# A change to a kernel

A Trainium2 kernel in Tile for eight cores. Each change is traced through the code before it is run; then its result is given, and at the end why.

## The inputs

From the reference program:

~~~python
kernel_name = 'mk_seq_preln_d1_jaxref_r8_a25577'
_drawn_inputs = setup_float32
def setup_float32(seed: int=0):
    np.random.seed(seed)
    _w = jnp.asarray
    def _L0_attn_setup():
        import jax, jax.numpy as jnp
        import numpy as np
        import math
        D_MODEL = 256
        N_HEADS = 16
        D_HEAD = 128
        BATCH = 2
        SEQ = 256
        key = jax.random.key(0)
        ks = jax.random.split(key, 5)
        std = 0.02
        x = jax.random.normal(ks[0], (BATCH, SEQ, D_MODEL), dtype=jnp.float32)
        W_Q = std * jax.random.normal(ks[1], (N_HEADS, D_HEAD, D_MODEL), dtype=jnp.float32)
        W_K = std * jax.random.normal(ks[2], (N_HEADS, D_HEAD, D_MODEL), dtype=jnp.float32)
        W_V = std * jax.random.normal(ks[3], (N_HEADS, D_HEAD, D_MODEL), dtype=jnp.float32)
        W_O = std * jax.random.normal(ks[4], (N_HEADS, D_MODEL, D_HEAD), dtype=jnp.float32)
        return {'x': x, 'W_Q': W_Q, 'W_K': W_K, 'W_V': W_V, 'W_O': W_O}
    _L0_attn_in = _L0_attn_setup()
    def _L0_ffn_setup():
        import jax, jax.numpy as jnp
        import numpy as np
        LN_EPS = 1e-05
        Q_EPS = 1e-05
        def ternary_quantize(w):
            scale = jnp.mean(jnp.abs(w))
            return jnp.clip(jnp.round(w / (scale + Q_EPS)), -1.0, 1.0)
        def layernorm(x, gamma, beta):
            mu = jnp.mean(x, axis=-1, keepdims=True)
            var = jnp.mean(jnp.square(x - mu), axis=-1, keepdims=True)
            return (x - mu) * jax.lax.rsqrt(var + LN_EPS) * gamma + beta
        key = jax.random.key(0)
        k_x, k_w = jax.random.split(key)
        B, S, D_IN, D_OUT = (4, 256, 256, 256)
        x = jax.random.normal(k_x, (B, S, D_IN), dtype=jnp.float32)
        std = np.sqrt(2.0 / D_OUT).astype(np.float32)
        weight = jax.random.normal(k_w, (D_OUT, D_IN), dtype=jnp.float32) * std
        bias = jnp.zeros((D_OUT,), dtype=jnp.float32)
        ln_gamma = jnp.ones((D_IN,), dtype=jnp.float32)
        ln_beta = jnp.zeros((D_IN,), dtype=jnp.float32)
        return {'x': x, 'weight': weight, 'bias': bias, 'ln_gamma': ln_gamma, 'ln_beta': ln_beta}
    _L0_ffn_in = _L0_ffn_setup()
    _d = {'L0_attn_x': _L0_attn_in['x'], 'L0_attn_W_Q': _L0_attn_in['W_Q'], 'L0_attn_W_K': _L0_attn_in['W_K'], 'L0_attn_W_V': _L0_attn_in['W_V'], 'L0_attn_W_O': _L0_attn_in['W_O'], 'L0_ffn_weight': _L0_ffn_in['weight'], 'L0_ffn_bias': _L0_ffn_in['bias'], 'L0_ffn_ln_gamma': _L0_ffn_in['ln_gamma'], 'L0_ffn_ln_beta': _L0_ffn_in['ln_beta']}
    _x0 = _d['L0_attn_x']
    _d['L0_attn_x'] = jax.random.normal(jax.random.fold_in(jax.random.key(0), 1), (2, 1024, 256), dtype=_x0.dtype)
    del _x0
    return _d
def setup_float32(seed=0):
    import zlib
    import numpy as np
    out = dict(_drawn_inputs(seed))
    spreads = {'L0_ffn_bias': (0.0, 0.8), 'L0_ffn_ln_gamma': (1.0, 0.2), 'L0_ffn_ln_beta': (0.0, 0.1)}
    factors = {'L0_attn_W_Q': 8.0, 'L0_attn_W_K': 8.0}
    for name, (base, spread) in spreads.items():
        noise = np.random.default_rng([zlib.crc32(name.encode()), seed]).standard_normal(out[name].shape)
        drawn = base * np.exp(spread * noise) if base else spread * noise
        out[name] = jnp.asarray(drawn.astype(out[name].dtype))
    for name, factor in factors.items():
        out[name] = (out[name] * factor).astype(out[name].dtype)
    return out
def setup_inputs():
    return {k: jnp.asarray(v).astype(jnp.bfloat16) for k, v in setup_float32(0).items()}
~~~

## The kernel

This version passes the check below.

~~~python
import concourse.bass as bass
import concourse.tile as tile
from concourse import mybir
from concourse.masks import make_identity
ACT = mybir.ActivationFunctionType
ALU = mybir.AluOpType
AX = mybir.AxisListType
BF = mybir.dt.bfloat16
F32 = mybir.dt.float32
SCALE = 128.0 ** -0.5
GROUPS = [list(range(8))]
VS = 130
def input_shard_spec():
    return {}
def kernel(tc, ins, outs):
    nc = tc.nc
    x = ins["L0_attn_x"]
    wq, wk, wv, wo = (ins["L0_attn_" + n] for n in ("W_Q", "W_K", "W_V", "W_O"))
    wf = ins["L0_ffn_weight"]
    out = outs[0]
    pid = nc.partition_id()
    b = pid // 4
    g = pid % 4
    with (
        tc.sbuf_pool(name="const", bufs=1) as cp,
        tc.sbuf_pool(name="work", bufs=2) as wp,
        tc.sbuf_pool(name="pt", bufs=6) as pp,
        tc.psum_pool(name="ps_s", bufs=2) as pss,
        tc.psum_pool(name="ps_z", bufs=2) as psz,
        tc.psum_pool(name="ps_m", bufs=2) as psm,
    ):
        xs = cp.tile([128, 8, 256], BF, name="xs")
        xr = x[:, :, :].rearrange("b (t p) d -> p (b t) d", p=128)
        for i in range(4):
            nc.sync.dma_start(out=xs[:, 2 * i:2 * i + 2, :], in_=xr[:, bass.ds(b * 8 + 2 * i, 2), :])
        wn = {}
        for n, w in (("k", wk), ("q", wq), ("v", wv)):
            t = cp.tile([128, 4, 256], BF, name="wn_" + n)
            nc.scalar.dma_start(out=t[:], in_=w[bass.ds(g * 4, 4), :, :].rearrange("h e d -> e h d"))
            wn[n] = t
        won = cp.tile([128, 4, 2, 128], BF, name="won")
        nc.scalar.dma_start(out=won[:], in_=wo[bass.ds(g * 4, 4), :, :].rearrange("h (m p) e -> p h m e", p=128))
        wfn = cp.tile([128, 2, 256], BF, name="wfn")
        nc.sync.dma_start(out=wfn[:], in_=wf[:, :].rearrange("(m p) i -> p m i", p=128))
        gam = cp.tile([128, 2], BF, name="gam")
        bet = cp.tile([128, 2], BF, name="bet")
        bia = cp.tile([1, 256], BF, name="bia")
        nc.sync.dma_start(out=gam[:], in_=ins["L0_ffn_ln_gamma"][:].rearrange("(m p) -> p m", p=128))
        nc.sync.dma_start(out=bet[:], in_=ins["L0_ffn_ln_beta"][:].rearrange("(m p) -> p m", p=128))
        nc.sync.dma_start(out=bia[:], in_=ins["L0_ffn_bias"][:].unsqueeze(0))
        xown = []
        for c in range(2):
            t = cp.tile([128, 256], BF, name=f"xown{c}")
            for bb in range(2):
                nc.sync.dma_start(out=t[bb * 64:(bb + 1) * 64, :], in_=x[bb, bass.ds(pid * 64 + c * 512, 64), :])
            xown.append(t)
        ident = cp.tile([128, 128], BF, name="ident")
        make_identity(nc, ident[:])
        ones = cp.tile([128, 128], BF, name="ones")
        nc.gpsimd.memset(ones[:], 1.0)
        ones32 = cp.tile([128, 128], F32, name="ones32")
        nc.gpsimd.memset(ones32[:], 1.0)
        ones_s = cp.tile([128, 1], BF, name="ones_s")
        nc.gpsimd.memset(ones_s[:], 1.0 / 256)
        nhalf = cp.tile([128, 2], F32, name="nhalf")
        nc.gpsimd.memset(nhalf[:], -0.5)
        cneg = cp.tile([128, 128], BF, name="cneg")
        nc.gpsimd.memset(cneg[:], -1.0 / 256)
        cdiag = cp.tile([128, 128], BF, name="cdiag")
        nc.vector.tensor_tensor(cdiag[:], ident[:], cneg[:], ALU.add)
        wT = {n: cp.tile([128, 2, 4, 128], BF, name="wT_" + n) for n in "kqv"}
        woT = cp.tile([128, 4, 2, 128], BF, name="woT")
        xnT = cp.tile([128, 2, 1024], BF, name="xnT")
        kT = cp.tile([128, 4, 1024], BF, name="kT")
        qT = cp.tile([128, 4, 1024], BF, name="qT")
        va = cp.tile([128, 8, 4, VS], BF, name="va")
        zT = cp.tile([128, 2, 4, 512], BF, name="zT")
        nc.gpsimd.memset(va[:, :, :, 128:129], 1.0)
        ev = [0]
        def evac(o, i):
            ev[0] += 1
            if ev[0] % 2:
                nc.vector.tensor_copy(o, i)
            else:
                nc.scalar.copy(o, i)
        def w_transpose(n):
            ps = psm.tile([128, 8, 128], BF, name="ps_t", tag="mm")
            for d in range(2):
                for h in range(4):
                    nc.tensor.transpose(ps[:, d * 4 + h, :], wn[n][:, h, d * 128:(d + 1) * 128], ident[:])
            evac(wT[n][:].rearrange("p d h e -> p (d h) e"), ps[:])
        def wo_transpose():
            ps = psm.tile([128, 8, 128], BF, name="ps_t", tag="mm")
            for h in range(4):
                for m in range(2):
                    nc.tensor.transpose(ps[:, h * 2 + m, :], won[:, h, m, :], ident[:])
            evac(woT[:].rearrange("p h m e -> p (h m) e"), ps[:])
        def ln_tiles(i):
            xn = wp.tile([128, 2, 256], BF, name="xn", bufs=3)
            st = wp.tile([128, 2, 6], F32, name="st", bufs=3)
            mv = wp.tile([128, 2, 2], F32, name="mv", bufs=3)
            rs = wp.tile([128, 2], F32, name="rs", bufs=3)
            nb = wp.tile([128, 2], F32, name="nb", bufs=3)
            for j in range(2):
                nc.vector.bn_stats(st[:, j, :], xs[:, 2 * i + j, :])
                nc.vector.bn_aggr(mv[:, j, :], st[:, j, :])
            nc.vector.tensor_scalar(nb[:], mv[:, :, 1], 1e-5, None, ALU.add)
            nc.gpsimd.tensor_tensor(rs[:], nb[:], nhalf[:], ALU.pow)
            nc.vector.scalar_tensor_tensor(nb[:], mv[:, :, 0], -1.0, rs[:], ALU.mult, ALU.mult)
            for j in range(2):
                nc.scalar.activation(xn[:, j, :], xs[:, 2 * i + j, :], ACT.Identity,
                                     bias=nb[:, j:j + 1], scale=rs[:, j:j + 1])
            ps = psm.tile([128, 2, 2, 128], BF, name="ps_x", tag="mm")
            for j in range(2):
                for d in range(2):
                    nc.tensor.transpose(ps[:, d, j, :], xn[:, j, d * 128:(d + 1) * 128], ident[:])
            nc.vector.tensor_copy(
                xnT[:, :, i * 256:(i + 1) * 256].rearrange("p d (j t) -> p d j t", j=2), ps[:])
        def proj(dst, wTt, h, hf):
            ps = psm.tile([128, 512], F32, name="ps_p", tag="mm")
            for d in range(2):
                nc.tensor.matmul(ps[:], wTt[:, d, h, :], xnT[:, d, hf * 512:(hf + 1) * 512],
                                 start=(d == 0), stop=(d == 1))
            evac(dst[:, h, hf * 512:(hf + 1) * 512], ps[:])
        def vproj(t):
            ps = psm.tile([128, 4, 128], F32, name="ps_v", tag="mm")
            for d in range(2):
                nc.tensor.matmul(ps[:].rearrange("p h e -> p (h e)"), xnT[:, d, t * 128:(t + 1) * 128],
                                 wT["v"][:, d, :, :].rearrange("p h e -> p (h e)"),
                                 start=(d == 0), stop=(d == 1))
            evac(va[:, t, :, 0:128], ps[:])
        PAIRS = {1: [(0, 1), (2, 3), (4, 5), (6, 7)], 0: [(0, 1), (2, 3)]}
        def scores(h, c):
            loc = {}
            for (ma, mb) in PAIRS[c]:
                s = pss.tile([128, 1024], F32, name="s")
                p = pp.tile([128, 1024], BF, name="p")
                col = 0
                for m in (ma, mb):
                    q0 = max(c * 512, m * 128)
                    n = (c + 1) * 512 - q0
                    nc.tensor.matmul(s[:, col:col + n], kT[:, h, m * 128:(m + 1) * 128],
                                     qT[:, h, q0:q0 + n], start=True, stop=True)
                    loc[m] = (p, col, q0)
                    col += n
                nc.scalar.activation(p[:, 0:col], s[:, 0:col], ACT.Exp, scale=SCALE)
                if ma >= c * 4:
                    ca, cb = loc[ma][1], loc[mb][1]
                    ap = p[:, ca:ca + 2 * (cb - ca)].rearrange("p (k n) -> p k n", k=2)[:, :, 0:128]
                    nc.gpsimd.affine_select(ap, ap, pattern=[[0, 2], [1, 128]], compare_op=ALU.is_ge,
                                            fill=0.0, base=0, channel_multiplier=-1)
            return loc
        def attend(h, c, loc):
            pt = psm.tile([128, 512], BF, name="ps_zt", tag="mm")
            for jj in range(2):
                zp = psz.tile([128, 2, 256], F32, name="zp")
                for k in range(2):
                    j = c * 4 + jj * 2 + k
                    for m in range(j + 1):
                        p, col, q0 = loc[m]
                        o = col + j * 128 - q0
                        nc.tensor.matmul(zp[:, k, 0:129], p[:, o:o + 128], va[:, m, h, 0:129],
                                         start=(m == 0), stop=(m == j))
                r = wp.tile([128, 2], F32, name="r", bufs=4)
                e = wp.tile([128, 2], F32, name="e", bufs=4)
                z = wp.tile([128, 2, 128], BF, name="z", bufs=4)
                nc.vector.reciprocal(r[:], zp[:, :, 128])
                nc.vector.tensor_scalar(e[:], r[:], 2.0 ** 80, -(2.0 ** 80), ALU.max, ALU.add)
                nc.vector.scalar_tensor_tensor(r[:], e[:], 3e38, r[:], ALU.mult, ALU.add)
                nc.vector.tensor_tensor(z[:], zp[:, :, 0:128], r[:].unsqueeze(2).to_broadcast([128, 2, 128]), ALU.mult)
                for k in range(2):
                    nc.tensor.transpose(pt[:, (jj * 2 + k) * 128:(jj * 2 + k + 1) * 128], z[:, k, :], ident[:])
            evac(zT[:, c, h, :], pt[:])
        def oproj(c, send):
            for m in range(2):
                ps = psm.tile([128, 8, 64], F32, name="ps_o", tag="mm")
                for h in range(4):
                    nc.tensor.matmul(ps[:].rearrange("p s t -> p (s t)"), woT[:, h, m, :], zT[:, c, h, :],
                                     start=(h == 0), stop=(h == 3))
                evac(send[:, :, m, :], ps[:])
        wqT = cp.tile([128, 2, 256], BF, name="wqT")
        wgT = cp.tile([128, 2, 256], BF, name="wgT")
        bias_bc = cp.tile([128, 256], F32, name="bias_bc")
        def ffn_prep():
            wab = wp.tile([128, 1], F32, name="wab", bufs=1)
            nc.vector.tensor_reduce(wab[:], wfn[:].rearrange("p m i -> p (m i)"), AX.X, ALU.add,
                                    apply_absolute_value=True)
            ps1 = psm.tile([128, 1], F32, name="ps_1", tag="mm")
            nc.tensor.matmul(ps1[:], ones32[:], wab[:], start=True, stop=True)
            thr = wp.tile([128, 2], F32, name="thr", bufs=1)
            nc.vector.tensor_scalar(thr[:, 0:1], ps1[:], 1.0 / 65536, 1e-5, ALU.mult, ALU.add)
            nc.vector.tensor_scalar(thr[:, 1:2], thr[:, 0:1], -0.5, 0.0, ALU.mult, ALU.add)
            nc.vector.tensor_scalar(thr[:, 0:1], thr[:, 0:1], 0.5, 0.0, ALU.mult, ALU.add)
            ps = psm.tile([128, 2, 2, 128], BF, name="ps_w", tag="mm")
            for i in range(2):
                for m in range(2):
                    nc.tensor.transpose(ps[:, i, m, :], wfn[:, m, i * 128:(i + 1) * 128], ident[:])
            up = wp.tile([128, 512], F32, name="up", bufs=1)
            dn = wp.tile([128, 512], F32, name="dn", bufs=1)
            pf = ps[:].rearrange("p i m o -> p (i m o)")
            nc.vector.tensor_scalar(up[:], pf, thr[:, 0:1], 0.0, ALU.is_gt, ALU.add)
            nc.vector.tensor_scalar(dn[:], pf, thr[:, 1:2], 0.0, ALU.is_lt, ALU.add)
            nc.gpsimd.tensor_tensor(wqT[:].rearrange("p i o -> p (i o)"), up[:], dn[:], ALU.subtract)
            betb = wp.tile([128, 2, 128], BF, name="betb", bufs=1)
            gamf = wp.tile([128, 2], F32, name="gamf", bufs=1)
            nc.gpsimd.tensor_copy(gamf[:], gam[:])
            for i in range(2):
                nc.gpsimd.tensor_scalar(wgT[:, i, :], wqT[:, i, :], gamf[:, i:i + 1], None, ALU.mult)
            nc.gpsimd.tensor_copy(betb[:], bet[:].unsqueeze(2).to_broadcast([128, 2, 128]))
            psb = psm.tile([128, 256], F32, name="ps_b", tag="mm")
            for i in range(2):
                nc.tensor.matmul(psb[:], betb[:, i, :], wqT[:, i, :], start=(i == 0), stop=False)
            nc.tensor.matmul(psb[:], ones[0:1, :], bia[:], start=False, stop=True)
            nc.vector.tensor_copy(bias_bc[:], psb[:])
        def exchange1(c, send, recv):
            with tc.collective(replica_groups=GROUPS, shared_outs=[recv[:]], sems=1) as cc:
                (s,) = cc.sems
                inc = cc.remote_dma_broadcast_einops(recv[:], send[:], remote_sem=s, rearrange="R P S F -> S P R F")
                cc.wait_inc(s, inc, acquire=[recv[:]])
        def tail(c, recv):
            rv = recv[:].rearrange("p (b g) (m t) -> p g m b t", b=2, m=2)
            px = psm.tile([128, 2, 2, 64], F32, name="ps_x1", tag="mm")
            for m in range(2):
                o = px[:, m, :, :]
                nc.tensor.matmul(o, xown[c][:, m * 128:(m + 1) * 128], ident[:], start=True, stop=False)
                for gg in range(4):
                    nc.tensor.matmul(o, ident[:], rv[:, gg, m, :, :], start=False, stop=(gg == 3))
            x1 = wp.tile([128, 2, 128], BF, name="x1")
            nc.vector.tensor_copy(x1[:], px[:].rearrange("p m b t -> p m (b t)"))
            pc = psm.tile([128, 2, 128], F32, name="ps_c", tag="mm")
            for m in range(2):
                for i in range(2):
                    nc.tensor.matmul(pc[:, m, :], (cdiag if i == m else cneg)[:], x1[:, i, :],
                                     start=(i == 0), stop=(i == 1))
            xc = wp.tile([128, 2, 128], BF, name="xc")
            sq = wp.tile([128, 2, 128], BF, name="sq")
            nc.vector.tensor_copy(xc[:], pc[:])
            nc.scalar.activation(sq[:], pc[:], ACT.Square)
            pr = psz.tile([128, 2, 128], F32, name="ps_r", tag="zp")
            for m in range(2):
                nc.tensor.matmul(pr[:, m, :], x1[:, m, :], ident[:], start=True, stop=True)
            res = wp.tile([128, 256], F32, name="res")
            nc.vector.tensor_tensor(res[:], pr[:].rearrange("p m o -> p (m o)"), bias_bc[:], ALU.add)
            py = psm.tile([128, 256], F32, name="ps_y", tag="mm")
            for m in range(2):
                nc.tensor.matmul(py[:], xc[:, m, :], wgT[:, m, :], start=(m == 0), stop=(m == 1))
            pv = psz.tile([128, 1], F32, name="ps_var", tag="zp")
            for m in range(2):
                nc.tensor.matmul(pv[:], sq[:, m, :], ones_s[:], start=(m == 0), stop=(m == 1))
            rs = wp.tile([128, 1], F32, name="rs2")
            vs = wp.tile([128, 1], F32, name="vs")
            nc.vector.tensor_scalar(vs[:], pv[:], 1e-5, None, ALU.add)
            nc.gpsimd.tensor_tensor(rs[:], vs[:], nhalf[:, 0:1], ALU.pow)
            y = wp.tile([128, 256], BF, name="y")
            nc.vector.scalar_tensor_tensor(y[:], py[:], rs[:], res[:], ALU.mult, ALU.add)
            return y
        def exchange2(c, y, every):
            with tc.collective(replica_groups=GROUPS, shared_outs=[every[:]], sems=1) as cc:
                (s,) = cc.sems
                inc = cc.remote_dma_broadcast_einops(every[:], y[:], remote_sem=s, repeat="R p f -> S p R f")
                cc.wait_inc(s, inc, acquire=[every[:]])
            for bb, eng in ((0, nc.sync), (1, nc.scalar)):
                eng.dma_start(out=out[bb, c * 512:(c + 1) * 512, :].rearrange("(s t) f -> t s f", t=64),
                              in_=every[bb * 64:(bb + 1) * 64, :, :])
        send = [cp.tile([128, 8, 2, 64], BF, name=f"send{c}") for c in range(2)]
        recv = [cp.tile([128, 8, 128], BF, name=f"recv{c}") for c in range(2)]
        every = [cp.tile([128, 8, 256], BF, name=f"every{c}") for c in range(2)]
        w_transpose("k")
        w_transpose("q")
        w_transpose("v")
        wo_transpose()
        for i in range(4):
            ln_tiles(i)
        proj(kT, wT["k"], 0, 0)
        proj(kT, wT["k"], 0, 1)
        proj(qT, wT["q"], 0, 1)
        ffn_prep()
        pend = None
        for h in range(4):
            loc = scores(h, 1)
            if h == 0:
                for t in range(8):
                    vproj(t)
            if h < 3:
                proj(kT, wT["k"], h + 1, 0)
                proj(kT, wT["k"], h + 1, 1)
                proj(qT, wT["q"], h + 1, 1)
            proj(qT, wT["q"], h, 0)
            if pend:
                attend(*pend)
            pend = (h, 1, loc)
        for h in range(4):
            loc = scores(h, 0)
            attend(*pend)
            if h == 0:
                oproj(1, send[1])
                exchange1(1, send[1][:].rearrange("p s m t -> p s (m t)"), recv[1])
            pend = (h, 0, loc)
        attend(*pend)
        oproj(0, send[0])
        exchange1(0, send[0][:].rearrange("p s m t -> p s (m t)"), recv[0])
        y1 = tail(1, recv[1])
        exchange2(1, y1, every[1])
        y0 = tail(0, recv[0])
        exchange2(0, y0, every[0])
~~~

## The check

Each version is built for the chip and then run in the instruction-level simulator with its race detector on. The run must end, and the outputs must be finite and agree with the reference within bounds. A version can fail by a data race, a semaphore race, a deadlock, NaN or inf, wrong values, a read of memory that it has not written, or a refusal by the build. The simulator fills memory that was never written with NaN and refuses most reads of bytes that still belong to an earlier tile. Tile gives a tile its slot at its first write; tiles of one tag take their slots in the order in which the code first writes them, while other ready work may be reordered; a deadlock over slots is found when the kernel is built. The race detector takes semaphore waits and drains, with what follows from them, as order. Queue order serves between TensorE's matmuls and transposes, except in the row-tile case below; on another engine it does not order a compute instruction's write after an earlier compute instruction's read, whatever the distance. It also counts as data races, when nothing orders them, two engines on one PSUM bank and 32-partition quadrant, reads included; two matmuls from different row tiles of one tiling mode into one bank and quadrant; and two Pool instructions in which different Q7 cores both read or both write the same 16 partitions, the cores being counted from each operand's start partition. A wait on an engine's compute instruction covers its earlier compute instructions. Most reads of SBUF or PSUM bytes last written under another tensor's name are refused, padding included.

## Change 1, to the kernel above

~~~diff
--- before.py
+++ after.py
@@ -5,11 +5,18 @@
 ACT = mybir.ActivationFunctionType
 ALU = mybir.AluOpType
 AX = mybir.AxisListType
+ET = mybir.EngineType
 BF = mybir.dt.bfloat16
 F32 = mybir.dt.float32
 SCALE = 128.0 ** -0.5
 GROUPS = [list(range(8))]
 VS = 130
+GUARD = 2.0 ** -47
+CH = {
+    "H": (512, 512, [(0, 1), (2, 3), (4, 5), (6, 7)]),
+    "M": (256, 256, [(0, 1, 2, 3)]),
+    "L": (0, 256, [(0, 1)]),
+}
 def input_shard_spec():
     return {}
 def kernel(tc, ins, outs):
@@ -24,22 +31,28 @@
     with (
         tc.sbuf_pool(name="const", bufs=1) as cp,
         tc.sbuf_pool(name="work", bufs=2) as wp,
-        tc.sbuf_pool(name="pt", bufs=6) as pp,
+        tc.sbuf_pool(name="pt", bufs=10) as pp,
         tc.psum_pool(name="ps_s", bufs=2) as pss,
         tc.psum_pool(name="ps_z", bufs=2) as psz,
         tc.psum_pool(name="ps_m", bufs=2) as psm,
+        tc.manual_schedule(engines={ET.PE, ET.Activation, ET.DVE, ET.Pool, ET.SP}),
     ):
         xs = cp.tile([128, 8, 256], BF, name="xs")
         xr = x[:, :, :].rearrange("b (t p) d -> p (b t) d", p=128)
-        for i in range(4):
-            nc.sync.dma_start(out=xs[:, 2 * i:2 * i + 2, :], in_=xr[:, bass.ds(b * 8 + 2 * i, 2), :])
-        wn = {}
-        for n, w in (("k", wk), ("q", wq), ("v", wv)):
-            t = cp.tile([128, 4, 256], BF, name="wn_" + n)
-            nc.scalar.dma_start(out=t[:], in_=w[bass.ds(g * 4, 4), :, :].rearrange("h e d -> e h d"))
-            wn[n] = t
+        def load_x(eng, i):
+            eng.dma_start(out=xs[:, 2 * i:2 * i + 2, :], in_=xr[:, bass.ds(b * 8 + 2 * i, 2), :])
+        wn = {n: cp.tile([128, 4, 256], BF, name="wn_" + n) for n in "kqv"}
         won = cp.tile([128, 4, 2, 128], BF, name="won")
-        nc.scalar.dma_start(out=won[:], in_=wo[bass.ds(g * 4, 4), :, :].rearrange("h (m p) e -> p h m e", p=128))
+        def load_w(eng, n, w):
+            eng.dma_start(out=wn[n][:], in_=w[bass.ds(g * 4, 4), :, :].rearrange("h e d -> e h d"))
+        load_x(nc.sync, 0)
+        load_w(nc.scalar, "k", wk)
+        load_x(nc.sync, 1)
+        load_x(nc.scalar, 2)
+        load_w(nc.sync, "q", wq)
+        load_x(nc.scalar, 3)
+        load_w(nc.sync, "v", wv)
+        nc.sync.dma_start(out=won[:], in_=wo[bass.ds(g * 4, 4), :, :].rearrange("h (m p) e -> p h m e", p=128))
         wfn = cp.tile([128, 2, 256], BF, name="wfn")
         nc.sync.dma_start(out=wfn[:], in_=wf[:, :].rearrange("(m p) i -> p m i", p=128))
         gam = cp.tile([128, 2], BF, name="gam")
@@ -48,258 +61,281 @@
         nc.sync.dma_start(out=gam[:], in_=ins["L0_ffn_ln_gamma"][:].rearrange("(m p) -> p m", p=128))
         nc.sync.dma_start(out=bet[:], in_=ins["L0_ffn_ln_beta"][:].rearrange("(m p) -> p m", p=128))
         nc.sync.dma_start(out=bia[:], in_=ins["L0_ffn_bias"][:].unsqueeze(0))
-        xown = []
-        for c in range(2):
-            t = cp.tile([128, 256], BF, name=f"xown{c}")
+        xown = {}
+        for c, (t0, n, _) in CH.items():
+            T = n // 8
+            xown[c] = cp.tile([2 * T, 256], BF, name="xown" + c)
             for bb in range(2):
-                nc.sync.dma_start(out=t[bb * 64:(bb + 1) * 64, :], in_=x[bb, bass.ds(pid * 64 + c * 512, 64), :])
-            xown.append(t)
+                nc.sync.dma_start(out=xown[c][bb * T:(bb + 1) * T, :], in_=x[bb, bass.ds(pid * T + t0, T), :])
+        nc.scalar.preload_act_table_set("natural_log_exp_and_others")
+        dum = cp.tile([128, 512], BF, name="dum")
+        nc.vector.memset(dum[:], 0.0)
+        eps = cp.tile([128, 1], F32, name="eps")
+        nc.vector.memset(eps[:], 1e-5)
         ident = cp.tile([128, 128], BF, name="ident")
         make_identity(nc, ident[:])
         ones = cp.tile([128, 128], BF, name="ones")
         nc.gpsimd.memset(ones[:], 1.0)
         ones32 = cp.tile([128, 128], F32, name="ones32")
         nc.gpsimd.memset(ones32[:], 1.0)
-        ones_s = cp.tile([128, 1], BF, name="ones_s")
-        nc.gpsimd.memset(ones_s[:], 1.0 / 256)
-        nhalf = cp.tile([128, 2], F32, name="nhalf")
-        nc.gpsimd.memset(nhalf[:], -0.5)
-        cneg = cp.tile([128, 128], BF, name="cneg")
-        nc.gpsimd.memset(cneg[:], -1.0 / 256)
-        cdiag = cp.tile([128, 128], BF, name="cdiag")
-        nc.vector.tensor_tensor(cdiag[:], ident[:], cneg[:], ALU.add)
+        va = cp.tile([128, 8, 4, VS], BF, name="va")
+        nc.gpsimd.memset(va[:, :, :, 128:129], GUARD)
         wT = {n: cp.tile([128, 2, 4, 128], BF, name="wT_" + n) for n in "kqv"}
         woT = cp.tile([128, 4, 2, 128], BF, name="woT")
         xnT = cp.tile([128, 2, 1024], BF, name="xnT")
         kT = cp.tile([128, 4, 1024], BF, name="kT")
         qT = cp.tile([128, 4, 1024], BF, name="qT")
-        va = cp.tile([128, 8, 4, VS], BF, name="va")
-        zT = cp.tile([128, 2, 4, 512], BF, name="zT")
-        nc.gpsimd.memset(va[:, :, :, 128:129], 1.0)
-        ev = [0]
-        def evac(o, i):
-            ev[0] += 1
-            if ev[0] % 2:
-                nc.vector.tensor_copy(o, i)
-            else:
-                nc.scalar.copy(o, i)
-        def w_transpose(n):
-            ps = psm.tile([128, 8, 128], BF, name="ps_t", tag="mm")
+        zT = cp.tile([128, 4, 1024], BF, name="zT")
+        xoT = {c: cp.tile([128, 2, CH[c][1] // 4], BF, name="xoT" + c) for c in CH}
+        V, S = nc.vector.tensor_copy, nc.scalar.copy
+        def mm(shape, dt=F32):
+            return psm.tile(shape, dt, name="mm", tag="mm")
+        for _ in range(2):
+            d = mm([128, 512])
+            for _ in range(4):
+                nc.tensor.matmul(d[:], dum[:, 0:128], dum[:], start=True, stop=True)
+        def w_transpose(n, ev):
+            ps = mm([128, 8, 128], BF)
             for d in range(2):
                 for h in range(4):
                     nc.tensor.transpose(ps[:, d * 4 + h, :], wn[n][:, h, d * 128:(d + 1) * 128], ident[:])
-            evac(wT[n][:].rearrange("p d h e -> p (d h) e"), ps[:])
+            ev(wT[n][:].rearrange("p d h e -> p (d h) e"), ps[:])
         def wo_transpose():
-            ps = psm.tile([128, 8, 128], BF, name="ps_t", tag="mm")
+            ps = mm([128, 8, 128], BF)
             for h in range(4):
                 for m in range(2):
                     nc.tensor.transpose(ps[:, h * 2 + m, :], won[:, h, m, :], ident[:])
-            evac(woT[:].rearrange("p h m e -> p (h m) e"), ps[:])
-        def ln_tiles(i):
-            xn = wp.tile([128, 2, 256], BF, name="xn", bufs=3)
-            st = wp.tile([128, 2, 6], F32, name="st", bufs=3)
-            mv = wp.tile([128, 2, 2], F32, name="mv", bufs=3)
-            rs = wp.tile([128, 2], F32, name="rs", bufs=3)
-            nb = wp.tile([128, 2], F32, name="nb", bufs=3)
+            nc.scalar.mul(woT[:].rearrange("p h m e -> p (h m) e"), ps[:], GUARD)
+        def ln_stats(i):
+            st = wp.tile([128, 2, 6], F32, name="st", bufs=4)
+            mv = wp.tile([128, 2, 2], F32, name="mv", bufs=4)
             for j in range(2):
                 nc.vector.bn_stats(st[:, j, :], xs[:, 2 * i + j, :])
+            for j in range(2):
                 nc.vector.bn_aggr(mv[:, j, :], st[:, j, :])
-            nc.vector.tensor_scalar(nb[:], mv[:, :, 1], 1e-5, None, ALU.add)
-            nc.gpsimd.tensor_tensor(rs[:], nb[:], nhalf[:], ALU.pow)
-            nc.vector.scalar_tensor_tensor(nb[:], mv[:, :, 0], -1.0, rs[:], ALU.mult, ALU.mult)
-            for j in range(2):
-                nc.scalar.activation(xn[:, j, :], xs[:, 2 * i + j, :], ACT.Identity,
-                                     bias=nb[:, j:j + 1], scale=rs[:, j:j + 1])
-            ps = psm.tile([128, 2, 2, 128], BF, name="ps_x", tag="mm")
-            for j in range(2):
+            rs = wp.tile([128, 2], F32, name="rs", bufs=4)
+            nc.scalar.activation(rs[:], mv[:, :, 1], ACT.Ln, bias=eps[:])
+            nc.scalar.activation(rs[:], rs[:], ACT.Exp, scale=-0.5)
+            return mv, rs
+        def ln_norm(i, mv, rs):
+            xn = wp.tile([128, 2, 256], BF, name="xn", bufs=4)
+            nb = wp.tile([128, 1], F32, name="nb", bufs=4)
+            nc.vector.scalar_tensor_tensor(nb[:], mv[:, 0, 0:1], -1.0, rs[:, 0:1], ALU.mult, ALU.mult)
+            nc.vector.tensor_scalar(xn[:, 1, :], xs[:, 2 * i + 1, :], mv[:, 1, 0:1], rs[:, 1:2],
+                                    ALU.subtract, ALU.mult)
+            nc.scalar.activation(xn[:, 0, :], xs[:, 2 * i, :], ACT.Identity, bias=nb[:], scale=rs[:, 0:1])
+            return xn
+        def x_transpose(i, xn, ev):
+            ps = mm([128, 2, 2, 128], BF)
+            for j in (1, 0):
                 for d in range(2):
                     nc.tensor.transpose(ps[:, d, j, :], xn[:, j, d * 128:(d + 1) * 128], ident[:])
-            nc.vector.tensor_copy(
-                xnT[:, :, i * 256:(i + 1) * 256].rearrange("p d (j t) -> p d j t", j=2), ps[:])
-        def proj(dst, wTt, h, hf):
-            ps = psm.tile([128, 512], F32, name="ps_p", tag="mm")
+            ev(xnT[:, :, i * 256:(i + 1) * 256].rearrange("p d (j t) -> p d j t", j=2), ps[:])
+        def proj(dst, n, h, hf, ev):
+            ps = mm([128, 512])
             for d in range(2):
-                nc.tensor.matmul(ps[:], wTt[:, d, h, :], xnT[:, d, hf * 512:(hf + 1) * 512],
+                nc.tensor.matmul(ps[:], wT[n][:, d, h, :], xnT[:, d, hf * 512:(hf + 1) * 512],
                                  start=(d == 0), stop=(d == 1))
-            evac(dst[:, h, hf * 512:(hf + 1) * 512], ps[:])
-        def vproj(t):
-            ps = psm.tile([128, 4, 128], F32, name="ps_v", tag="mm")
+            ev(dst[:, h, hf * 512:(hf + 1) * 512], ps[:])
+        def vproj(t, ev):
+            ps = mm([128, 4, 128])
             for d in range(2):
                 nc.tensor.matmul(ps[:].rearrange("p h e -> p (h e)"), xnT[:, d, t * 128:(t + 1) * 128],
                                  wT["v"][:, d, :, :].rearrange("p h e -> p (h e)"),
                                  start=(d == 0), stop=(d == 1))
-            evac(va[:, t, :, 0:128], ps[:])
-        PAIRS = {1: [(0, 1), (2, 3), (4, 5), (6, 7)], 0: [(0, 1), (2, 3)]}
-        def scores(h, c):
-            loc = {}
-            for (ma, mb) in PAIRS[c]:
-                s = pss.tile([128, 1024], F32, name="s")
-                p = pp.tile([128, 1024], BF, name="p")
-                col = 0
-                for m in (ma, mb):
-                    q0 = max(c * 512, m * 128)
-                    n = (c + 1) * 512 - q0
-                    nc.tensor.matmul(s[:, col:col + n], kT[:, h, m * 128:(m + 1) * 128],
-                                     qT[:, h, q0:q0 + n], start=True, stop=True)
-                    loc[m] = (p, col, q0)
-                    col += n
-                nc.scalar.activation(p[:, 0:col], s[:, 0:col], ACT.Exp, scale=SCALE)
-                if ma >= c * 4:
-                    ca, cb = loc[ma][1], loc[mb][1]
-                    ap = p[:, ca:ca + 2 * (cb - ca)].rearrange("p (k n) -> p k n", k=2)[:, :, 0:128]
-                    nc.gpsimd.affine_select(ap, ap, pattern=[[0, 2], [1, 128]], compare_op=ALU.is_ge,
-                                            fill=0.0, base=0, channel_multiplier=-1)
-            return loc
-        def attend(h, c, loc):
-            pt = psm.tile([128, 512], BF, name="ps_zt", tag="mm")
-            for jj in range(2):
-                zp = psz.tile([128, 2, 256], F32, name="zp")
-                for k in range(2):
-                    j = c * 4 + jj * 2 + k
-                    for m in range(j + 1):
-                        p, col, q0 = loc[m]
-                        o = col + j * 128 - q0
-                        nc.tensor.matmul(zp[:, k, 0:129], p[:, o:o + 128], va[:, m, h, 0:129],
-                                         start=(m == 0), stop=(m == j))
-                r = wp.tile([128, 2], F32, name="r", bufs=4)
-                e = wp.tile([128, 2], F32, name="e", bufs=4)
-                z = wp.tile([128, 2, 128], BF, name="z", bufs=4)
-                nc.vector.reciprocal(r[:], zp[:, :, 128])
-                nc.vector.tensor_scalar(e[:], r[:], 2.0 ** 80, -(2.0 ** 80), ALU.max, ALU.add)
-                nc.vector.scalar_tensor_tensor(r[:], e[:], 3e38, r[:], ALU.mult, ALU.add)
-                nc.vector.tensor_tensor(z[:], zp[:, :, 0:128], r[:].unsqueeze(2).to_broadcast([128, 2, 128]), ALU.mult)
-                for k in range(2):
-                    nc.tensor.transpose(pt[:, (jj * 2 + k) * 128:(jj * 2 + k + 1) * 128], z[:, k, :], ident[:])
-            evac(zT[:, c, h, :], pt[:])
-        def oproj(c, send):
-            for m in range(2):
-                ps = psm.tile([128, 8, 64], F32, name="ps_o", tag="mm")
-                for h in range(4):
-                    nc.tensor.matmul(ps[:].rearrange("p s t -> p (s t)"), woT[:, h, m, :], zT[:, c, h, :],
-                                     start=(h == 0), stop=(h == 3))
-                evac(send[:, :, m, :], ps[:])
+            ev(va[:, t, :, 0:128], ps[:])
+        loc = {}
+        def scores(h, c, i):
+            t0, nq, pairs = CH[c]
+            s = pss.tile([128, 1024], F32, name="s")
+            p = pp.tile([128, 1024], BF, name="p")
+            col, diag = 0, []
+            for m in pairs[i]:
+                q0 = max(t0, m * 128)
+                n = t0 + nq - q0
+                nc.tensor.matmul(s[:, col:col + n], kT[:, h, m * 128:(m + 1) * 128],
+                                 qT[:, h, q0:q0 + n], start=True, stop=True)
+                loc[h, c, m] = (p, col, q0)
+                if m * 128 >= t0:
+                    diag.append(col)
+                col += n
+            nc.scalar.activation(p[:, 0:col], s[:, 0:col], ACT.Exp, scale=SCALE)
+            if diag:
+                ca, cb = diag
+                ap = p[:, ca:ca + 2 * (cb - ca)].rearrange("p (k n) -> p k n", k=2)[:, :, 0:128]
+                nc.gpsimd.affine_select(ap, ap, pattern=[[0, 2], [1, 128]], compare_op=ALU.is_ge,
+                                        fill=0.0, base=0, channel_multiplier=-1)
+        zt = {}
+        def pv(h, c, jj):
+            j0 = CH[c][0] // 128 + jj * 2
+            zp = psz.tile([128, 2, 256], F32, name="zp")
+            for k in range(2):
+                j = j0 + k
+                for m in range(j + 1):
+                    p, col, q0 = loc[h, c, m]
+                    o = col + j * 128 - q0
+                    nc.tensor.matmul(zp[:, k, 0:129], p[:, o:o + 128], va[:, m, h, 0:129],
+                                     start=(m == 0), stop=(m == j))
+            r = wp.tile([128, 2], F32, name="r", bufs=4)
+            z = wp.tile([128, 2, 128], BF, name="z", bufs=4)
+            nc.vector.reciprocal(r[:], zp[:, :, 128])
+            nc.vector.tensor_tensor(z[:], zp[:, :, 0:128], r[:].unsqueeze(2).to_broadcast([128, 2, 128]), ALU.mult)
+            zt[h, c, jj] = z
+        def ztr(h, c, jj, ev):
+            t0 = CH[c][0] + jj * 256
+            pt = mm([128, 256], BF)
+            for k in range(2):
+                nc.tensor.transpose(pt[:, k * 128:(k + 1) * 128], zt[h, c, jj][:, k, :], ident[:])
+            ev(zT[:, h, t0:t0 + 256], pt[:])
+        send = {c: cp.tile([128, 8, 2, CH[c][1] // 8], BF, name="send" + c) for c in CH}
+        recv = {c: cp.tile([128, 8, CH[c][1] // 4], BF, name="recv" + c) for c in CH}
+        every = {c: cp.tile([CH[c][1] // 4, 8, 256], BF, name="every" + c) for c in CH}
+        def oproj(c, m, ev):
+            t0, n, _ = CH[c]
+            ps = mm([128, 8, n // 8])
+            for h in range(4):
+                nc.tensor.matmul(ps[:].rearrange("p s t -> p (s t)"), woT[:, h, m, :], zT[:, h, t0:t0 + n],
+                                 start=(h == 0), stop=(h == 3))
+            ev(send[c][:, :, m, :], ps[:])
         wqT = cp.tile([128, 2, 256], BF, name="wqT")
         wgT = cp.tile([128, 2, 256], BF, name="wgT")
         bias_bc = cp.tile([128, 256], F32, name="bias_bc")
-        def ffn_prep():
+        nws_bc = cp.tile([128, 256], F32, name="nws_bc")
+        thr = cp.tile([128, 2], F32, name="thr")
+        def ffn_prep1():
             wab = wp.tile([128, 1], F32, name="wab", bufs=1)
             nc.vector.tensor_reduce(wab[:], wfn[:].rearrange("p m i -> p (m i)"), AX.X, ALU.add,
                                     apply_absolute_value=True)
-            ps1 = psm.tile([128, 1], F32, name="ps_1", tag="mm")
+            ps1 = mm([128, 1])
             nc.tensor.matmul(ps1[:], ones32[:], wab[:], start=True, stop=True)
-            thr = wp.tile([128, 2], F32, name="thr", bufs=1)
-            nc.vector.tensor_scalar(thr[:, 0:1], ps1[:], 1.0 / 65536, 1e-5, ALU.mult, ALU.add)
-            nc.vector.tensor_scalar(thr[:, 1:2], thr[:, 0:1], -0.5, 0.0, ALU.mult, ALU.add)
-            nc.vector.tensor_scalar(thr[:, 0:1], thr[:, 0:1], 0.5, 0.0, ALU.mult, ALU.add)
-            ps = psm.tile([128, 2, 2, 128], BF, name="ps_w", tag="mm")
+            nc.vector.tensor_scalar(thr[:, 0:1], ps1[:], 0.5 / 65536, 0.5e-5, ALU.mult, ALU.add)
+            nc.vector.tensor_scalar(thr[:, 1:2], ps1[:], -0.5 / 65536, -0.5e-5, ALU.mult, ALU.add)
+        def ffn_prep2():
+            ps = mm([128, 2, 2, 128], BF)
             for i in range(2):
                 for m in range(2):
                     nc.tensor.transpose(ps[:, i, m, :], wfn[:, m, i * 128:(i + 1) * 128], ident[:])
-            up = wp.tile([128, 512], F32, name="up", bufs=1)
-            dn = wp.tile([128, 512], F32, name="dn", bufs=1)
+            up = wp.tile([128, 512], BF, name="up", bufs=1)
+            dn = wp.tile([128, 512], BF, name="dn", bufs=1)
             pf = ps[:].rearrange("p i m o -> p (i m o)")
-            nc.vector.tensor_scalar(up[:], pf, thr[:, 0:1], 0.0, ALU.is_gt, ALU.add)
-            nc.vector.tensor_scalar(dn[:], pf, thr[:, 1:2], 0.0, ALU.is_lt, ALU.add)
+            nc.vector.tensor_scalar(up[:], pf, thr[:, 0:1], None, ALU.is_gt)
+            nc.vector.tensor_scalar(dn[:], pf, thr[:, 1:2], None, ALU.is_lt)
             nc.gpsimd.tensor_tensor(wqT[:].rearrange("p i o -> p (i o)"), up[:], dn[:], ALU.subtract)
-            betb = wp.tile([128, 2, 128], BF, name="betb", bufs=1)
             gamf = wp.tile([128, 2], F32, name="gamf", bufs=1)
             nc.gpsimd.tensor_copy(gamf[:], gam[:])
             for i in range(2):
                 nc.gpsimd.tensor_scalar(wgT[:, i, :], wqT[:, i, :], gamf[:, i:i + 1], None, ALU.mult)
-            nc.gpsimd.tensor_copy(betb[:], bet[:].unsqueeze(2).to_broadcast([128, 2, 128]))
-            psb = psm.tile([128, 256], F32, name="ps_b", tag="mm")
+        def ffn_prep3():
+            betb = wp.tile([128, 2, 128], BF, name="betb", bufs=1)
+            nc.vector.tensor_copy(betb[:], bet[:].unsqueeze(2).to_broadcast([128, 2, 128]))
+            psb = mm([128, 2, 256])
             for i in range(2):
-                nc.tensor.matmul(psb[:], betb[:, i, :], wqT[:, i, :], start=(i == 0), stop=False)
-            nc.tensor.matmul(psb[:], ones[0:1, :], bia[:], start=False, stop=True)
-            nc.vector.tensor_copy(bias_bc[:], psb[:])
-        def exchange1(c, send, recv):
-            with tc.collective(replica_groups=GROUPS, shared_outs=[recv[:]], sems=1) as cc:
+                nc.tensor.matmul(psb[:, 0, :], betb[:, i, :], wqT[:, i, :], start=(i == 0), stop=False)
+            nc.tensor.matmul(psb[:, 0, :], ones[0:1, :], bia[:], start=False, stop=True)
+            for i in range(2):
+                nc.tensor.matmul(psb[:, 1, :], ones[:], wgT[:, i, :], start=(i == 0), stop=(i == 1))
+            nc.vector.tensor_copy(bias_bc[:], psb[:, 0, :])
+            nc.scalar.mul(nws_bc[:], psb[:, 1, :], -1.0)
+        def xown_transpose(c):
+            n = CH[c][1] // 4
+            ps = mm([128, 2, n], BF)
+            for m in range(2):
+                nc.tensor.transpose(ps[:, m, :], xown[c][:, m * 128:(m + 1) * 128], ident[0:n, 0:n])
+            nc.vector.tensor_copy(xoT[c][:], ps[:])
+        def exchange1(c):
+            with tc.collective(replica_groups=GROUPS, shared_outs=[recv[c][:]], sems=1, stream="a" + c) as cc:
                 (s,) = cc.sems
-                inc = cc.remote_dma_broadcast_einops(recv[:], send[:], remote_sem=s, rearrange="R P S F -> S P R F")
-                cc.wait_inc(s, inc, acquire=[recv[:]])
-        def tail(c, recv):
-            rv = recv[:].rearrange("p (b g) (m t) -> p g m b t", b=2, m=2)
-            px = psm.tile([128, 2, 2, 64], F32, name="ps_x1", tag="mm")
+                inc = cc.remote_dma_broadcast_einops(
+                    recv[c][:], send[c][:].rearrange("p s m t -> p s (m t)"), remote_sem=s,
+                    rearrange="R P S F -> S P R F")
+                cc.wait_inc(s, inc, acquire=[recv[c][:]])
+        ys = {}
+        def tail(c):
+            n = CH[c][1] // 4
+            rv = recv[c][:].rearrange("p (b g) (m t) -> p g m b t", b=2, m=2)
+            slots = [xoT[c][:]] + [rv[:, gg] for gg in range(4)]
+            px = psz.tile([n, 2, 128], F32, name="zp")
             for m in range(2):
-                o = px[:, m, :, :]
-                nc.tensor.matmul(o, xown[c][:, m * 128:(m + 1) * 128], ident[:], start=True, stop=False)
-                for gg in range(4):
-                    nc.tensor.matmul(o, ident[:], rv[:, gg, m, :, :], start=False, stop=(gg == 3))
-            x1 = wp.tile([128, 2, 128], BF, name="x1")
-            nc.vector.tensor_copy(x1[:], px[:].rearrange("p m b t -> p m (b t)"))
-            pc = psm.tile([128, 2, 128], F32, name="ps_c", tag="mm")
+                for k, sl in enumerate(slots):
+                    nc.tensor.matmul(px[:, m, :], sl[:, m], ident[:], start=(k == 0), stop=(k == 4))
+            py = mm([n, 256])
             for m in range(2):
-                for i in range(2):
-                    nc.tensor.matmul(pc[:, m, :], (cdiag if i == m else cneg)[:], x1[:, i, :],
-                                     start=(i == 0), stop=(i == 1))
-            xc = wp.tile([128, 2, 128], BF, name="xc")
-            sq = wp.tile([128, 2, 128], BF, name="sq")
-            nc.vector.tensor_copy(xc[:], pc[:])
-            nc.scalar.activation(sq[:], pc[:], ACT.Square)
-            pr = psz.tile([128, 2, 128], F32, name="ps_r", tag="zp")
-            for m in range(2):
-                nc.tensor.matmul(pr[:, m, :], x1[:, m, :], ident[:], start=True, stop=True)
-            res = wp.tile([128, 256], F32, name="res")
-            nc.vector.tensor_tensor(res[:], pr[:].rearrange("p m o -> p (m o)"), bias_bc[:], ALU.add)
-            py = psm.tile([128, 256], F32, name="ps_y", tag="mm")
-            for m in range(2):
-                nc.tensor.matmul(py[:], xc[:, m, :], wgT[:, m, :], start=(m == 0), stop=(m == 1))
-            pv = psz.tile([128, 1], F32, name="ps_var", tag="zp")
-            for m in range(2):
-                nc.tensor.matmul(pv[:], sq[:, m, :], ones_s[:], start=(m == 0), stop=(m == 1))
-            rs = wp.tile([128, 1], F32, name="rs2")
-            vs = wp.tile([128, 1], F32, name="vs")
-            nc.vector.tensor_scalar(vs[:], pv[:], 1e-5, None, ALU.add)
-            nc.gpsimd.tensor_tensor(rs[:], vs[:], nhalf[:, 0:1], ALU.pow)
-            y = wp.tile([128, 256], BF, name="y")
-            nc.vector.scalar_tensor_tensor(y[:], py[:], rs[:], res[:], ALU.mult, ALU.add)
-            return y
-        def exchange2(c, y, every):
-            with tc.collective(replica_groups=GROUPS, shared_outs=[every[:]], sems=1) as cc:
+                for k, sl in enumerate(slots):
+                    nc.tensor.matmul(py[:], sl[:, m], wgT[:, m, :], start=(m + k == 0), stop=(m == 1 and k == 4))
+            st = wp.tile([n, 6], F32, name="st2")
+            mv = wp.tile([n, 2], F32, name="mv2")
+            rs = wp.tile([n, 1], F32, name="rs2")
+            pxf = px[:].rearrange("p m o -> p (m o)")
+            nc.vector.bn_stats(st[:], pxf)
+            nc.vector.bn_aggr(mv[:], st[:])
+            nc.scalar.activation(rs[:], mv[:, 1:2], ACT.Ln, bias=eps[0:n, :])
+            nc.scalar.activation(rs[:], rs[:], ACT.Exp, scale=-0.5)
+            rb = wp.tile([n, 256], F32, name="rb")
+            nc.vector.tensor_tensor(rb[:], pxf, bias_bc[0:n, :], ALU.add)
+            t = wp.tile([n, 256], F32, name="t")
+            nc.vector.scalar_tensor_tensor(t[:], nws_bc[0:n, :], mv[:, 0:1], py[:], ALU.mult, ALU.add)
+            y = wp.tile([n, 256], BF, name="y", bufs=3)
+            nc.vector.scalar_tensor_tensor(y[:], t[:], rs[:], rb[:], ALU.mult, ALU.add)
+            ys[c] = y
+        def exchange2(c):
+            t0, n, _ = CH[c]
+            T = n // 8
+            with tc.collective(replica_groups=GROUPS, shared_outs=[every[c][:]], sems=1, stream="g" + c) as cc:
                 (s,) = cc.sems
-                inc = cc.remote_dma_broadcast_einops(every[:], y[:], remote_sem=s, repeat="R p f -> S p R f")
-                cc.wait_inc(s, inc, acquire=[every[:]])
-            for bb, eng in ((0, nc.sync), (1, nc.scalar)):
-                eng.dma_start(out=out[bb, c * 512:(c + 1) * 512, :].rearrange("(s t) f -> t s f", t=64),
-                              in_=every[bb * 64:(bb + 1) * 64, :, :])
-        send = [cp.tile([128, 8, 2, 64], BF, name=f"send{c}") for c in range(2)]
-        recv = [cp.tile([128, 8, 128], BF, name=f"recv{c}") for c in range(2)]
-        every = [cp.tile([128, 8, 256], BF, name=f"every{c}") for c in range(2)]
-        w_transpose("k")
-        w_transpose("q")
-        w_transpose("v")
-        wo_transpose()
-        for i in range(4):
-            ln_tiles(i)
-        proj(kT, wT["k"], 0, 0)
-        proj(kT, wT["k"], 0, 1)
-        proj(qT, wT["q"], 0, 1)
-        ffn_prep()
-        pend = None
-        for h in range(4):
-            loc = scores(h, 1)
-            if h == 0:
-                for t in range(8):
-                    vproj(t)
-            if h < 3:
-                proj(kT, wT["k"], h + 1, 0)
-                proj(kT, wT["k"], h + 1, 1)
-                proj(qT, wT["q"], h + 1, 1)
-            proj(qT, wT["q"], h, 0)
-            if pend:
-                attend(*pend)
-            pend = (h, 1, loc)
-        for h in range(4):
-            loc = scores(h, 0)
-            attend(*pend)
-            if h == 0:
-                oproj(1, send[1])
-                exchange1(1, send[1][:].rearrange("p s m t -> p s (m t)"), recv[1])
-            pend = (h, 0, loc)
-        attend(*pend)
-        oproj(0, send[0])
-        exchange1(0, send[0][:].rearrange("p s m t -> p s (m t)"), recv[0])
-        y1 = tail(1, recv[1])
-        exchange2(1, y1, every[1])
-        y0 = tail(0, recv[0])
-        exchange2(0, y0, every[0])
+                inc = cc.remote_dma_broadcast_einops(every[c][:], ys[c][:], remote_sem=s, repeat="R p f -> S p R f")
+                cc.wait_inc(s, inc, acquire=[every[c][:]])
+            for bb, eng in ((0, nc.sync), (1, nc.scalar if c == "L" else nc.sync)):
+                eng.dma_start(out=out[bb, t0:t0 + n, :].rearrange("(s t) f -> t s f", t=T),
+                              in_=every[c][bb * T:(bb + 1) * T, :, :])
+        w_transpose("k", S)
+        a0 = ln_stats(0)
+        n0 = ln_norm(0, *a0)
+        a1 = ln_stats(1)
+        n1 = ln_norm(1, *a1)
+        x_transpose(0, n0, V)
+        a2 = ln_stats(2)
+        x_transpose(1, n1, V)
+        n2 = ln_norm(2, *a2)
+        w_transpose("q", S)
+        a3 = ln_stats(3)
+        proj(kT, "k", 0, 0, S)
+        n3 = ln_norm(3, *a3)
+        x_transpose(2, n2, V)
+        x_transpose(3, n3, V)
+        proj(qT, "q", 0, 1, V)
+        proj(kT, "k", 0, 1, S)
+        def run(mains, fills):
+            k = 0
+            for i, f in enumerate(mains):
+                f()
+                e = (i + 1) * len(fills) // len(mains)
+                while k < e:
+                    fills[k]()
+                    k += 1
+        L = lambda f, *a: (lambda: f(*a))
+        sc = lambda h: [L(scores, h, "H", i) for i in range(4)]
+        run(sc(0), [L(w_transpose, "v", V)] + [L(vproj, t, V if t % 2 else S) for t in range(8)]
+            + [L(proj, kT, "k", 1, 0, V), L(proj, kT, "k", 1, 1, V), L(proj, qT, "q", 1, 1, V)])
+        run(sc(1), [L(pv, 0, "H", 0), L(proj, kT, "k", 2, 0, V), L(ztr, 0, "H", 0, S), L(proj, kT, "k", 2, 1, V),
+                    L(pv, 0, "H", 1), L(proj, qT, "q", 2, 1, S), L(ztr, 0, "H", 1, V),
+                    L(proj, qT, "q", 0, 0, V), L(ffn_prep1), L(wo_transpose)])
+        run(sc(2), [L(pv, 1, "H", 0), L(proj, kT, "k", 3, 0, V), L(ztr, 1, "H", 0, S), L(proj, kT, "k", 3, 1, V),
+                    L(pv, 1, "H", 1), L(proj, qT, "q", 3, 1, S), L(ztr, 1, "H", 1, V),
+                    L(proj, qT, "q", 1, 0, V), L(ffn_prep2)])
+        run(sc(3), [L(pv, 2, "H", 0), L(proj, qT, "q", 2, 0, V), L(ztr, 2, "H", 0, S),
+                    L(pv, 2, "H", 1), L(proj, qT, "q", 3, 0, V), L(ztr, 2, "H", 1, V), L(ffn_prep3),
+                    L(xown_transpose, "H")])
+        sm = lambda h: L(scores, h, "M", 0)
+        sl = lambda h: L(scores, h, "L", 0)
+        for f in [
+            sm(0), L(pv, 3, "H", 0), sm(1), L(ztr, 3, "H", 0, S), L(pv, 3, "H", 1), sm(2), L(ztr, 3, "H", 1, V),
+            L(pv, 0, "M", 0), L(oproj, "H", 0, S), L(oproj, "H", 1, V), L(exchange1, "H"),
+            sm(3), L(ztr, 0, "M", 0, V), L(pv, 1, "M", 0), sl(0), L(ztr, 1, "M", 0, V), L(pv, 2, "M", 0), sl(1),
+            L(ztr, 2, "M", 0, V), L(pv, 3, "M", 0), sl(2), L(pv, 0, "L", 0), L(ztr, 3, "M", 0, V), sl(3),
+            L(xown_transpose, "M"), L(oproj, "M", 0, S), L(oproj, "M", 1, V), L(exchange1, "M"),
+            L(pv, 1, "L", 0), L(ztr, 0, "L", 0, S), L(pv, 2, "L", 0), L(ztr, 1, "L", 0, S),
+            L(pv, 3, "L", 0), L(ztr, 2, "L", 0, S), L(xown_transpose, "L"), L(ztr, 3, "L", 0, S),
+            L(oproj, "L", 0, S), L(oproj, "L", 1, V), L(exchange1, "L"),
+            L(tail, "H"), L(exchange2, "H"), L(tail, "M"), L(exchange2, "M"), L(tail, "L"), L(exchange2, "L"),
+        ]:
+            f()
~~~

### Trace

1. The hunks, in order.
 - Constants: `GUARD = 2^-47`; `CH` gives chunks H (512, 512), M (256, 256), L (0, 256).
 - Pools: `pt` goes to 10 buffers; `tc.manual_schedule` fixes five engines to code order.
 - Loads: spread over the SP and ACT queues; `xown` becomes a dict of `[2T, 256]` tiles.
 - Constant tiles: `dum`, `eps` and a table preload are new; `nhalf`, `cneg`, `cdiag` and `ones_s` go; the column `va[..., 128]` holds GUARD.
 - Layer norm: `ln_stats`/`ln_norm` use Ln and Exp.
 - Attention: `scores`, `pv`, `ztr` per chunk; `zT` is `[128, 4, 1024]`.
 - FFN: `ffn_prep1/2/3`, `nws_bc`; `tail` rewritten.
 - Exchanges: three chunks, each with its own `stream`.
 - The order list at the end.

2. Scaling. Does the guard keep values finite and cancel? The sum column yields sum·2^-47, so `r` = 2^47/sum and `z` = 2^47·attention. `nc.scalar.mul(woT..., GUARD)` multiplies W_O by 2^-47, a power of two, so the product is exact in scale. Scores have a spread near 6.5 (q and k about 2.56 each, times √128, times SCALE). A row holding one key may reach e^-35, about 2^-51; times 2^-47 is 2^-98, above fp32's normal minimum, and its reciprocal is 2^98. W_O near 0.02·2^-47 is normal in bf16. The removed `e` block only pushed tiny sums to infinity, so no ordinary row loses anything.

3. `scores` indices. H, pair (4,5): m=4 has q0 512, n 512, col 0; m=5 has q0 640, n 384, col 512; `diag` = [0, 512]. Pair (6,7): n 256 at 0, n 128 at 256; the view spans 0:512 but touches 0:128 and 256:384, all written (col ends at 384). Pair (0,1): `diag` is empty. M: cols 0, 256, 512, 768, total 896; `diag` = [512, 768], touching 512:640 and 768:896. No matmul crosses column 512, a bank edge. L: cols 0 and 256, `diag` = [0, 256]. All written before read.

4. `pv` offsets. M, j=3, m=3: 768+384−384 = 768. M, j=2, m=2: 512. L, j=1, m=0: 128. H, j=7, m=6: 0+896−768 = 128. These match the columns, and `ztr` writes `t0 + 256` columns that `oproj` reads per chunk.

5. Does fixed order create a slot cycle? PSUM: `s` is two banks × 2, `zp` 2, `mm` 2: eight banks. Every `mm` and `zp` tile is evacuated inside its own function, so its release precedes the next claim in code order. Tile `p`: 4 per head; in `run(sc(1))` ten fills spread 2, 5, 7, 10, so both `pv(0,"H",*)` run by the second main. Tiles 10 and 11 (head 2) need tiles 0 and 1, done. Tile 16 (`sm(0)`) needs tile 6 of head 1, read in `sc(2)`. Tile 22 (`sl(2)`) needs tile 12 of head 3, read by `pv(3,"H",1)` earlier. `z` has 4 slots and at most two waiting results. The third tail's `st2`, `rb` and `t` need the first tail's, already consumed, and `y` has 3. Each dependence points backwards, so no cycle.

6. Producers before consumers. `proj(kT,"k",0,0)` follows transposes 0 and 1; `qT` half 1 follows 2 and 3. `run(sc(0))` fills `wT["v"]`, all eight `vproj`, and head 1's k and q. `qT` half 0 of heads 0 to 3 is made in `sc(1)`, `sc(2)`, `sc(3)` twice, before `sm`. `oproj("M")` follows `ztr(3,"M")`; `oproj("L")` follows `ztr(3,"L")`. `wo_transpose` sits in `sc(1)`. `xown_transpose` for each chunk precedes its tail. All met.

7. `psb`: the group on `[:, 0, :]` ends before `start` on `[:, 1, :]` clears the bank's bits, which changes no data. Then DVE reads half 0 and ACT half 1: one bank, two engines. Is that a collision? Both are accesses to one tile, and Tile's bank tracking serialises a same-bank pair of engines within a tensor; `manual_schedule` fixes order and nothing printed drops those semaphores. The Trainium skill's PSUM page demands just such a guard per bank and quadrant.

8. `tail` algebra. `px[:, m, :]` = Σ slotᵀ·I, five matmuls per half, the halves consecutive; tokens land on partitions b·T+t, the order of `xown`. `py` accumulates ten matmuls with one start and one stop. `t` = py − mean·Σwg, since `nws_bc` is −(onesᵀ·wgT); then times `rs`, plus `px` + bias. This equals the layer norm with gamma folded in. `bias_bc` and `nws_bc` are sliced to `0:n`.

9. Operand legality in `tail`. `sl[:, m]` of `rv` is `[128, 2, T]`, now the stationary operand with two free dims (64+64, or 32+32); it counts n columns, matching the output's n partitions. The partition comes from dim 0 and later dims step within it. The ISA takes several step/count pairs, so this is legal on the chip; whether the builder accepts the unflattened stationary shape is not printed. Each DVE instruction has one PSUM tensor: `pxf` with `bias_bc`, `py` with `nws_bc`. `bn_stats` takes 256 fp32.

10. Small transposes: `xown["M"]` is `[64, 256]`, identity `[0:64, 0:64]`, output `[128, 64]` bf16 at an even unit step. Row start is partition 0, so no differing row tiles share a bank.

11. Activation tables. The skill's ScalarE page says the named set holds both exp and ln, with cheap functions in every set; Identity and Copy fit. Variance plus 1e-5 is positive, so Ln is finite, and `eps` is set by DVE first.

12. The dummy matmuls write two `mm` tiles nobody reads; `dum` is memset first, and the later TensorE write to those slots is in queue order.

13. Exchanges. `recv[c]` and `every[c]` are fresh per chunk and each collective has its own semaphore and stream; `wait_inc(..., acquire=...)` precedes readers. All cores run the same order, so every sender arrives. Send `[128, 8, 2T]`, receive `[128, 8, 2T]`; `every` is `[2T, 8, 256]` with T 64 or 32, matching the output's `t=T` rearrangement. The builder's handling of 64-partition broadcasts is not printed.

14. Weighing: no fault is shown. The riskiest new access is the DVE/ACT pair on `psb`, closed by both reads being of one tile that Tile serialises; the next is the two-dim stationary `rv` slice, whose count equals n. The forecast is that the version passes, with a build refusal as the leftover risk.

Verdict before the run: it passes the check (chance of passing: 80 in 100).

### Result

The version was refused by the build.

~~~text
AssertionError: matmul: the stationary operand (lhsT) lowers to [[1024, 128], [512, 2], [1, 64]], which must be a [K, M] pattern with exactly one free dimension (got 3 dims including the partition dim); slice or rearrange lhsT so its free dims merge (the compiler back end: "RHS AP can only have one free dimension")
~~~

## Trying a fix

Step 9 found the access: the stationary `sl[:, m]` of `rv` has two free dims, and it left their acceptance open. In the message, `[1024, 128]` is the partition dim of `recv["H"]`, `[512, 2]` is b and `[1, 64]` is t. A repair that keeps all n columns of `sl[:, m]` in one stationary operand has to supply b and t adjacent. A copy into a packed tile serves both `px` and `py` and keeps the exchange layout.

~~~diff
--- before.py
+++ after.py
@@ -253,6 +253,10 @@
         def tail(c):
             n = CH[c][1] // 4
-            rv = recv[c][:].rearrange("p (b g) (m t) -> p g m b t", b=2, m=2)
-            slots = [xoT[c][:]] + [rv[:, gg] for gg in range(4)]
+            T = n // 2
+            rc = wp.tile([128, 4, 2, n], BF, name="rc")
+            for bb, ev in ((0, V), (1, S)):
+                ev(rc[:, :, :, bb * T:(bb + 1) * T],
+                   recv[c][:, bb * 4:(bb + 1) * 4, :].rearrange("p g (m t) -> p g m t", m=2))
+            slots = [xoT[c][:]] + [rc[:, gg] for gg in range(4)]
             px = psz.tile([n, 2, 128], F32, name="zp")
             for m in range(2):
~~~

Each `sl[:, m]` becomes one contiguous run of n columns ordered b·T+t, for chunks H, M and L alike, so the refusal goes. The copies move bf16 unchanged and, as readers of `recv[c]`, wait for the exchange. New: `rc` takes 2 KiB in each of two buffers, and the third tail reuses the first's after its matmuls. The leftover risk is a fault behind this one, such as the 64-partition broadcast of `y`. Chance of passing: 77 in 100.

The patched version passed the check.

The run confirms that the packed `rc` tile gives both `px` and `py` a stationary operand that the build accepts for H, M and L, and that nothing behind the refusal fails the check; the patched version was not run on a chip. The patch cures the fault. It gives up reading `recv[c]` directly: each tail now makes two copies, one on DVE and one on ACT, before its matmuls.

## Why change 1 failed

The rule comes from the message: lhsT must be a [K, M] pattern with exactly one free dimension. Two free dims merge only where the outer step equals the inner step times its count, here T, while b steps 8·T in `recv`. Before the change the similar `rv[:, gg, m, :, :]` was the moving operand, with `ident[:]` stationary, so the rule did not apply to it.

On a chip. The build refuses this version, so no program exists and nothing reaches a chip.

The trace in hindsight. Step 9 went wrong. It reached the right operand and saw that `sl[:, m]` was "now the stationary operand with two free dims (64+64, or 32+32)", then said "this is legal on the chip" because the ISA takes several step/count pairs. That general encoding was taken as permission for lhsT, and the element count matching n was taken as enough. The strides were never formed; they show that b and t cannot merge. The step also set the acceptance aside as "not printed", and step 14 repeated the count, keeping a build refusal only as the leftover risk.

The printed code held a sign: the original kernel kept this pattern on the moving side, and its stationary operands were slices whose free dims merge, such as `xown[c][:, m * 128:(m + 1) * 128]`. That does not state the rule, but it marks the swap as new.

Step 5's "Every `mm` and `zp` tile is evacuated inside its own function" is too wide: the two dummy `mm` tiles are never read, as step 12 says, but the refusal does not turn on that.

To carry over. When a change moves a strided view from the moving to the stationary side of a matmul, write out its step and count pairs: the builder requires lhsT to lower to one free dimension, so each outer step must equal the inner step times its count.
